# A change to a kernel

A Trainium2 kernel in Tile for eight cores. Each change is traced through the code before it is run; then its result is given, and at the end why.

## The inputs

From the reference program:

~~~python
kernel_name = 'mk_xattn_ffn_d1_seqx_r8_41d876'
~~~

The reference program's inputs, by name, type and shape, before any split over the cores:

~~~text
x: bfloat16 [4, 256, 256]
ctx_1024: bfloat16 [4, 256, 128]
L0_xattn_in_proj_w: bfloat16 [256, 128]
L0_xattn_conv_w: bfloat16 [256, 4]
L0_xattn_conv_b: bfloat16 [256]
L0_xattn_x_proj_w: bfloat16 [40, 256]
L0_xattn_dt_proj_w: bfloat16 [256, 8]
L0_xattn_dt_proj_b: bfloat16 [256]
L0_xattn_A_log: bfloat16 [256, 16]
L0_xattn_D: bfloat16 [256]
L0_ffn_wg: bfloat16 [8, 256]
L0_ffn_gate_w: bfloat16 [8, 256, 512]
L0_ffn_up_w: bfloat16 [8, 256, 512]
L0_ffn_down_w: bfloat16 [8, 512, 256]
L0_ffn_shared_gate_w: bfloat16 [256, 512]
L0_ffn_shared_up_w: bfloat16 [256, 512]
L0_ffn_shared_down_w: bfloat16 [512, 256]
~~~

## The kernel

This version passes the check below.

~~~python
import numpy as np
import ml_dtypes
import concourse.bass as bass
import concourse.tile as tile
from concourse import mybir
BF = mybir.dt.bfloat16
F32 = mybir.dt.float32
AF = mybir.ActivationFunctionType
ALU = mybir.AluOpType
GROUPS = [list(range(8))]
def input_shard_spec():
    return {
        "ctx_1024": (("core_b", "hbm"), None, None),
        "L0_xattn_dt_proj_w": ("core_a", None),
        "L0_xattn_dt_proj_b": ("core_a",),
        "L0_xattn_A_log": ("core_a", None),
        "L0_xattn_D": ("core_a",),
    }
def _consts():
    p = np.arange(128)
    m = np.arange(128)
    sel = (p[:, None, None] % 32 == 8 * np.arange(4)[None, :, None] + m[None, None, :] // 16)
    win = np.arange(248)[None, :] == 120 + m[:, None] // 16
    parts = [sel.reshape(128, 512), win]
    return np.concatenate([a.astype(np.float32) for a in parts], axis=1).astype(ml_dtypes.bfloat16)
def kernel(tc, ins, outs):
    nc = tc.nc
    x, ctx = ins["x"], ins["ctx_1024"]
    out = outs[0]
    c_sel = nc.inline_tensor(_consts(), name="kconst_b")
    with tc.sbuf_pool(name="c", bufs=1) as cp, tc.sbuf_pool(name="w", bufs=1) as wp, tc.sbuf_pool(
        name="s", bufs=1
    ) as sp, tc.psum_pool(name="pa", bufs=3) as pa, tc.psum_pool(name="pb", bufs=2) as pb, tc.psum_pool(
        name="pm", bufs=1
    ) as pm, tc.manual_schedule():
        body(tc, nc, ins, x, ctx, out, c_sel, cp, wp, sp, pa, pb, pm)
def body(tc, nc, ins, x, ctx, out, c_sel, cp, wp, sp, pa, pb, pm):
    V, S, G, T, Q = nc.vector, nc.scalar, nc.gpsimd, nc.tensor, nc.sync
    NU = 4
    cw = sp.tile([128, 2, 4], BF, name="cw")
    ipw = sp.tile([128, 2, 128], BF, name="ipw")
    ctxn = sp.tile([128, 2, 128], BF, name="ctxn")
    cvb = sp.tile([128, 2], BF, name="cvb")
    zr = sp.tile([128, 256], BF, name="zr")
    xk = [sp.tile([64, 256], BF, name=f"xk{c}") for c in range(2)]
    dtl = sp.tile([8, 256], BF, name="dtl")
    xbc = sp.tile([128, 2, 256], BF, name="xbc")
    dtw = sp.tile([128, 8], BF, name="dtw")
    alog = sp.tile([128, 16], BF, name="alog")
    dtb = sp.tile([128, 1], BF, name="dtb")
    dD = sp.tile([128, 1], BF, name="dD")
    wgn = sp.tile([8, 256], BF, name="wgn")
    csel = cp.tile([128, 760], BF, name="csel")
    ident = cp.tile([128, 128], BF, name="ident")
    id32 = cp.tile([128, 128], F32, name="id32")
    xpw = ins["L0_xattn_x_proj_w"]
    warm = cp.tile([128, 256], BF, name="warm")
    V.memset(warm[:], 0.0)
    S.preload_act_table_set("silu_and_others")
    Q.dma_start(out=cw[:], in_=ins["L0_xattn_conv_w"].rearrange("(k p) d -> p k d", p=128))
    Q.dma_start(out=ipw[:], in_=ins["L0_xattn_in_proj_w"].rearrange("(k p) d -> p k d", p=128))
    Q.dma_start(out=ctxn[:], in_=ctx[0].rearrange("(k p) d -> p k d", p=128))
    Q.dma_start(out=dtl[:], in_=xpw[0:8, :])
    for i in range(2):
        Q.dma_start(
            out=xbc[:, i, :], in_=xpw[8 + 16 * i : 24 + 16 * i, :].unsqueeze(0).to_broadcast([8, 16, 256])
        )
    Q.dma_start(out=csel[:], in_=c_sel[:, :])
    Q.dma_start(out=wgn[:], in_=ins["L0_ffn_wg"][:, :])
    pid = Q.partition_id()
    Q.dma_start(out=zr[:], in_=x.rearrange("b l c -> (b l) c")[bass.ds((pid % 4) * 256 + (pid // 4) * 128, 128), :])
    for c in range(2):
        Q.dma_start(out=xk[c][:], in_=x[:, bass.ds(pid * 16 + 128 * c, 16), :])
    G.memset(ident[:], 0.0)
    G.affine_select(
        out=ident[:], in_=ident[:], compare_op=ALU.not_equal, fill=1.0, base=0, pattern=[[-1, 128]],
        channel_multiplier=1,
    )
    G.dma_start(out=cvb[:], in_=ins["L0_xattn_conv_b"].rearrange("(k p) -> p k", p=128))
    G.dma_start(out=dtw[:], in_=ins["L0_xattn_dt_proj_w"][:, :])
    G.dma_start(out=dtb[:], in_=ins["L0_xattn_dt_proj_b"][:].unsqueeze(1))
    G.dma_start(out=alog[:], in_=ins["L0_xattn_A_log"][:, :])
    G.dma_start(out=dD[:], in_=ins["L0_xattn_D"][:].unsqueeze(1))
    sel = csel[:, 0:512]
    win = csel[:, 512:760]
    gw = wp.tile([128, 9, 2, 512], BF, name="gw")
    uw = wp.tile([128, 9, 2, 512], BF, name="uw")
    dw = wp.tile([128, 9, 4, 256], BF, name="dw")
    def load(t, n, pat, e0, e1):
        if e0 == 8:
            Q.dma_start(out=t[:, 8], in_=ins[f"L0_ffn_shared_{n}_w"].rearrange(pat[2:], p=128))
        else:
            Q.dma_start(out=t[:, e0:e1], in_=ins[f"L0_ffn_{n}_w"][e0:e1].rearrange(pat, p=128))
    GP, DP = "e (k p) i -> p e k i", "e (k p) i -> p e k i"
    GP1, DP1 = "  (k p) i -> p k i", "  (k p) i -> p k i"
    load(gw, "gate", GP1, 8, 9)
    load(uw, "up", GP1, 8, 9)
    for e in range(0, 8, 2):
        load(gw, "gate", GP, e, e + 2)
    for e in range(0, 6, 2):
        load(uw, "up", GP, e, e + 2)
    pwm = pm.tile([128, 256], F32, name="pwm", tag="po")
    def keep_warm(n):
        for _ in range(n):
            T.matmul(pwm[:], lhsT=warm[:, 0:128], rhs=warm[:], start=True, stop=True)
    keep_warm(11)
    ctxT = sp.tile([128, 259], BF, name="ctxT")
    V.memset(ctxT[:, 0:3], 0.0)
    dA = [[sp.tile([128, 4, 130], F32, name=f"dA{c}{q}") for q in range(NU)] for c in range(2)]
    dBu = [[sp.tile([128, 4, 130], BF, name=f"dBu{c}{q}") for q in range(NU)] for c in range(2)]
    hs = [[sp.tile([128, 4, 130], F32, name=f"hs{c}{q}") for q in range(NU)] for c in range(2)]
    hc = [[sp.tile([128, 4, 128], BF, name=f"hc{c}{q}") for q in range(NU)] for c in range(2)]
    dub = [[sp.tile([128, 4, 128], BF, name=f"dub{c}{q}") for q in range(NU)] for c in range(2)]
    eps = cp.tile([128, 1], F32, name="eps")
    nhalf = cp.tile([128, 1], F32, name="nhalf")
    V.memset(eps[:], 1e-5)
    V.memset(nhalf[:], -0.5)
    for c in range(2):
        for q in range(NU):
            V.memset(dA[c][q][:, :, 0:2], 0.0)
            V.memset(dBu[c][q][:, :, 0:2], 0.0)
    vpid = V.partition_id()
    h = vpid // 4
    V.tensor_copy(id32[:], ident[:])
    cw32 = sp.tile([128, 4], F32, name="cw32")
    diag = sp.tile([128, 2, 4, 128], BF, name="diag")
    wk = sp.tile([128, 2, 4, 128], BF, name="wk")
    V.tensor_copy(cw32[:], cw[:, 1, :])
    for i, k in ((0, 0), (0, 1), (0, 2), (0, 3), (1, 0)):
        V.tensor_scalar(
            out=diag[:, i, k, :], in0=ident[:], scalar1=cw[:, i, k : k + 1], scalar2=None, op0=ALU.mult
        )
    for k in range(1, 4):
        S.activation(diag[:, 1, k, :], ident[:], AF.Copy, scale=cw32[:, k : k + 1])
    pw = [pa.tile([128, 512], F32, name="pw", tag="a") for _ in range(2)]
    T.matmul(pw[0][:], lhsT=ipw[:, 0, :], rhs=diag[:, 0].rearrange("p k e -> p (k e)"), start=True, stop=True)
    pt = pb.tile([128, 2, 128], BF, name="pt", tag="b")
    for i in range(2):
        T.transpose(pt[:, i, :], ctxn[:, i, :], ident[:])
    keep_warm(1)
    T.matmul(pw[1][:], lhsT=ipw[:, 1, :], rhs=diag[:, 1].rearrange("p k e -> p (k e)"), start=True, stop=True)
    ptd = pb.tile([8, 128], BF, name="ptd", tag="b")
    T.transpose(ptd[:], dtw[:], ident[:])
    wkf = wk[:].rearrange("p a k e -> p a (k e)")
    V.tensor_copy(wkf[:, 0, 0:256], pw[0][:, 0:256])
    S.copy(wkf[:, 0, 256:512], pw[0][:, 256:512])
    V.tensor_copy(ctxT[:, 3:259], pt[:].rearrange("p k d -> p (k d)"))
    S.copy(wkf[:, 1, 0:256], pw[1][:, 0:256])
    V.tensor_copy(wkf[:, 1, 256:512], pw[1][:, 256:512])
    dtwT = sp.tile([8, 128], BF, name="dtwT")
    V.tensor_copy(dtwT[:], ptd[:])
    pu = pa.tile([128, 2, 256], F32, name="pu", tag="a")
    for i in range(2):
        for k in range(4):
            T.matmul(pu[:, i, :], lhsT=wk[:, i, k, :], rhs=ctxT[:, k : k + 256], start=(k == 0), stop=(k == 3))
    u = sp.tile([128, 2, 256], BF, name="u")
    for i in range(2):
        S.activation(u[:, i, :], pu[:, i, :], AF.Silu, bias=cvb[:, i : i + 1])
    S.preload_act_table_set("natural_log_exp_and_others")
    zst = sp.tile([128, 6], F32, name="zst")
    zmv = sp.tile([128, 2], F32, name="zmv")
    V.bn_stats(zst[:], zr[:])
    V.bn_aggr(zmv[:], zst[:])
    zve = sp.tile([128, 1], F32, name="zve")
    zrs = sp.tile([128, 1], F32, name="zrs")
    G.tensor_tensor(zve[:], zmv[:, 1:2], eps[:], op=ALU.add)
    G.tensor_tensor(zrs[:], zve[:], nhalf[:], op=ALU.pow)
    pwd = pb.tile([128, 2, 128], F32, name="pwd", tag="b")
    for k in range(2):
        T.matmul(pwd[:, k, :], lhsT=dtl[:, k * 128 : (k + 1) * 128], rhs=dtwT[:], start=True, stop=True)
    ptb = pa.tile([128, 4, 128], BF, name="ptb", tag="a")
    for i in range(2):
        for k in range(2):
            T.transpose(ptb[:, 2 * i + k, :], xbc[:, i, k * 128 : (k + 1) * 128], ident[:])
    wdt = sp.tile([128, 2, 128], BF, name="wdt")
    V.tensor_copy(wdt[:], pwd[:])
    wbc = sp.tile([128, 2, 2, 128], BF, name="wbc")
    V.tensor_copy(wbc[:].rearrange("p a b c -> p (a b c)"), ptb[:].rearrange("p a b -> p (a b)"))
    A = sp.tile([128, 16], F32, name="A")
    S.activation(A[:], alog[:], AF.Exp)
    selA = sp.tile([128, 32, 16], BF, name="selA")
    um = sp.tile([128, 256], BF, name="um")
    pd = pb.tile([128, 256], F32, name="pd", tag="b")
    for k in range(2):
        T.matmul(pd[:], lhsT=wdt[:, k, :], rhs=u[:, k, :], start=(k == 0), stop=(k == 1))
    pbc = pa.tile([128, 2, 256], F32, name="pbc", tag="a")
    for i in range(2):
        for k in range(2):
            T.matmul(pbc[:, i, :], lhsT=wbc[:, i, k, :], rhs=u[:, k, :], start=(k == 0), stop=(k == 1))
    dm = sp.tile([128, 256], F32, name="dm")
    de = sp.tile([128, 256], F32, name="de")
    dl = sp.tile([128, 256], F32, name="dl")
    bc = sp.tile([128, 2, 256], BF, name="bc")
    delta = sp.tile([128, 256], BF, name="delta")
    du = sp.tile([128, 256], BF, name="du")
    CS = [slice(0, 128), slice(128, 256)]
    V.tensor_scalar(out=dm[:, CS[0]], in0=pd[:, CS[0]], scalar1=dtb[:], scalar2=40.0, op0=ALU.add, op1=ALU.min)
    V.tensor_copy(um[:], u[:].rearrange("p k l -> p (k l)")[:, bass.ds(h * 256, 256)])
    V.tensor_scalar(out=dm[:, CS[1]], in0=pd[:, CS[1]], scalar1=dtb[:], scalar2=40.0, op0=ALU.add, op1=ALU.min)
    S.activation(de[:, CS[0]], dm[:, CS[0]], AF.Exp)
    S.activation(dl[:, CS[0]], de[:, CS[0]], AF.Ln, bias=1.0)
    S.activation(de[:, CS[1]], dm[:, CS[1]], AF.Exp)
    S.activation(dl[:, CS[1]], de[:, CS[1]], AF.Ln, bias=1.0)
    V.tensor_tensor(
        selA[:], sel.rearrange("p (r n) -> p r n", n=16), A[:].unsqueeze(1).to_broadcast([128, 32, 16]), op=ALU.mult
    )
    V.tensor_copy(bc[:, 0, :], pbc[:, 0, :])
    S.copy(bc[:, 1, :], pbc[:, 1, :])
    for c in range(2):
        V.scalar_tensor_tensor(delta[:, CS[c]], pd[:, CS[c]], dtb[:], dl[:, CS[c]], op0=ALU.add, op1=ALU.max)
        V.tensor_tensor(du[:, CS[c]], delta[:, CS[c]], um[:, CS[c]], op=ALU.mult)
        if c == 0:
            zn = sp.tile([128, 256], F32, name="zn")
            V.tensor_scalar(out=zn[:], in0=zr[:], scalar1=zmv[:, 0:1], scalar2=zrs[:], op0=ALU.subtract, op1=ALU.mult)
    units = [(c, q) for c in range(2) for q in range(NU)]
    def feed(c, q):
        cs = CS[c]
        qs = slice(32 * q, 32 * q + 32)
        pA = pa.tile([128, 4, 128], F32, name="pA", tag="a")
        pB = pb.tile([128, 4, 128], F32, name="pB", tag="b")
        for r in range(4):
            T.matmul(
                pA[:, r, :], lhsT=selA[qs, 8 * r : 8 * r + 8, :].rearrange("p a n -> p (a n)"), rhs=delta[qs, cs],
                start=True, stop=True,
            )
        for r in range(4):
            T.matmul(pB[:, r, :], lhsT=sel[qs, 128 * r : 128 * r + 128], rhs=du[qs, cs], start=True, stop=True)
        S.activation(dA[c][q][:, :, 2:130], pA[:], AF.Exp, scale=-1.0)
        if (c, q) == (0, 0):
            dub[0][0] = pB
        else:
            S.copy(dub[c][q][:], pB[:])
    def drive(c, q):
        V.tensor_tensor(
            dBu[c][q][:, :, 2:130], dub[c][q][:],
            bc[:, 0, CS[c]].unsqueeze(1).to_broadcast([128, 4, 128]), op=ALU.mult,
        )
    def scan(c, q):
        V.tensor_tensor_scan(
            hs[c][q][:].rearrange("p a l -> p (a l)"), dA[c][q][:].rearrange("p a l -> p (a l)"),
            dBu[c][q][:].rearrange("p a l -> p (a l)"), 0.0, op0=ALU.mult, op1=ALU.add,
        )
    def readout(c, q):
        if c == 0:
            G.tensor_copy(dBu[1][q][:, :, 1:2], hs[0][q][:, :, 129:130])
        G.tensor_tensor(
            hc[c][q][:], hs[c][q][:, :, 2:130], bc[:, 1, CS[c]].unsqueeze(1).to_broadcast([128, 4, 128]), op=ALU.mult
        )
    pys = {}
    def fold(c, q):
        if q == 0:
            pys[c] = pm.tile([128, 128], F32, name="py", tag="py")
            T.matmul(pys[c][:], lhsT=diagD[:], rhs=um[:, CS[c]], start=True, stop=False)
        for r in range(4):
            g = 4 * q + r
            T.matmul(
                pys[c][:], lhsT=win[:, 120 - 8 * g : 248 - 8 * g], rhs=hc[c][q][:, r, :], start=False, stop=(g == 15)
            )
    X = [sp.tile([128, 8, 16], F32, name=f"X{c}") for c in range(2)]
    F = [sp.tile([128, 4, 256], BF, name=f"F{c}") for c in range(2)]
    sz = sp.tile([128, 256], F32, name="sz")
    diagD = sp.tile([128, 128], BF, name="diagD")
    yg = [sp.tile([128, 128], F32, name=f"yg{c}") for c in range(2)]
    def gate(c):
        V.tensor_tensor(yg[c][:], pys[c][:], sz[:, CS[c]], op=ALU.mult)
    def exchange(c):
        with tc.collective(replica_groups=GROUPS, shared_outs=[X[c][:]], sems=1) as cc:
            (rs,) = cc.sems
            n = cc.remote_dma_broadcast_einops(
                X[c][:], yg[c][:], remote_sem=rs, rearrange="R p (S a) -> S p R a"
            )
            cc.wait_inc(rs, n, acquire=[X[c][:]])
    feed(0, 0)
    drive(0, 0)
    feed(0, 1)
    scan(0, 0)
    G.tensor_scalar(out=diagD[:], in0=ident[:], scalar1=dD[:], scalar2=None, op0=ALU.mult)
    readout(0, 0)
    feed(0, 2)
    drive(0, 1)
    drive(0, 2)
    scan(0, 1)
    feed(0, 3)
    readout(0, 1)
    drive(0, 3)
    scan(0, 2)
    readout(0, 2)
    ze = sp.tile([128, 256], F32, name="ze")
    zl = sp.tile([128, 256], F32, name="zl")
    zs = sp.tile([128, 256], F32, name="zs")
    feed(1, 0)
    S.activation(ze[:], zn[:], AF.Exp, scale=-1.0)
    S.activation(zl[:], ze[:], AF.Ln, bias=1.0)
    S.activation(zs[:], zl[:], AF.Exp, scale=-1.0)
    G.tensor_tensor(sz[:], zn[:], zs[:], op=ALU.mult)
    fold(0, 0)
    scan(0, 3)
    readout(0, 3)
    feed(1, 1)
    fold(0, 1)
    fold(0, 2)
    drive(1, 0)
    scan(1, 0)
    drive(1, 1)
    feed(1, 2)
    pwg = pb.tile([128, 2, 8], BF, name="pwg", tag="b")
    for k in range(2):
        T.transpose(pwg[:, k, :], wgn[:, k * 128 : (k + 1) * 128], ident[0:8, 0:8])
    wgT = sp.tile([128, 2, 8], F32, name="wgT")
    fold(0, 3)
    gate(0)
    exchange(0)
    readout(1, 0)
    V.tensor_copy(wgT[:], pwg[:])
    feed(1, 3)
    st = {}
    def ln_stats(c):
        ptx = pm.tile([64, 256], F32, name="ptx", tag="misc")
        Xk = X[c][:].rearrange("p (k b) a -> p k (b a)", k=2)
        for k in range(2):
            cols = slice(128 * k, 128 * k + 128)
            T.matmul(ptx[:, cols], lhsT=ident[0:64, 0:64], rhs=xk[c][:, cols], start=True, stop=False)
            T.matmul(ptx[:, cols], lhsT=Xk[:, k, :], rhs=id32[:], start=False, stop=True)
        Xb = sp.tile([128, 2, 64], BF, name=f"Xb{c}")
        G.tensor_copy(Xb[:], Xk)
        if c == 0:
            G.memset(uw[0:1, 6, 0, 0:1], 0.0)
            load(uw, "up", GP, 6, 8)
            load(dw, "down", DP1, 8, 9)
            load(dw, "down", DP, 0, 2)
            load(dw, "down", DP, 2, 4)
        else:
            G.memset(dw[0:1, 4, 0, 0:1], 0.0)
            load(dw, "down", DP, 4, 6)
            load(dw, "down", DP, 6, 8)
        s6 = sp.tile([64, 6], F32, name=f"s6{c}")
        mv = sp.tile([64, 2], F32, name=f"mv{c}")
        V.bn_stats(s6[:], ptx[:])
        V.bn_aggr(mv[:], s6[:])
        rstd = sp.tile([64, 1], F32, name=f"rstd{c}")
        if c == 0:
            lv = sp.tile([64, 1], F32, name="lv")
            S.activation(lv[:], mv[:, 1:2], AF.Ln, bias=eps[0:64, :])
            S.activation(rstd[:], lv[:], AF.Exp, scale=-0.5)
            S.preload_act_table_set("silu_and_others")
        else:
            ve = sp.tile([64, 1], F32, name="ve")
            G.tensor_tensor(ve[:], mv[:, 1:2], eps[0:64, :], op=ALU.add)
            G.tensor_tensor(rstd[:], ve[:], nhalf[0:64, :], op=ALU.pow)
        st[c] = dict(ptx=ptx, Xb=Xb, mv=mv, rstd=rstd)
    def ln_apply(c):
        d = st[c]
        xt = sp.tile([64, 256], F32, name=f"xt{c}")
        V.tensor_scalar(
            out=xt[:], in0=d["ptx"][:], scalar1=d["mv"][:, 0:1], scalar2=d["rstd"][:], op0=ALU.subtract, op1=ALU.mult
        )
        pxh = pm.tile([128, 2, 64], F32, name="pxh", tag="misc")
        for k in range(2):
            T.transpose(pxh[:, k, :], xt[:, 128 * k : 128 * k + 128], id32[0:64, 0:64])
        d["xb"] = xb = sp.tile([128, 2, 64], BF, name=f"xb{c}")
        d["xh"] = xh = sp.tile([128, 2, 64], F32, name=f"xh{c}")
        V.tensor_copy(xb[:], pxh[:])
        S.copy(xh[:], pxh[:])
        d["xtb"] = xtb = sp.tile([64, 256], BF, name=f"xtb{c}")
        G.tensor_copy(xtb[:], xt[:])
    def logits(c):
        d = st[c]
        pl = pm.tile([64, 8], F32, name="pl", tag="misc")
        d["pl"] = pl
        for k in range(2):
            T.matmul(pl[:], lhsT=d["xh"][:, k, :], rhs=wgT[:, k, :], start=(k == 0), stop=(k == 1))
    def route(c):
        d = st[c]
        pl = d["pl"]
        lg = sp.tile([64, 8], F32, name=f"lg{c}")
        V.tensor_copy(lg[:], pl[:])
        m8 = sp.tile([64, 8], F32, name=f"m8{c}")
        V.max(m8[:], lg[:])
        nb = sp.tile([64, 1], F32, name=f"nb{c}")
        V.tensor_scalar(out=nb[:], in0=m8[:, 0:1], scalar1=m8[:, 1:2], scalar2=-0.5, op0=ALU.add, op1=ALU.mult)
        th = sp.tile([64, 8], F32, name=f"th{c}")
        S.activation(th[:], lg[:], AF.Tanh, bias=nb[:])
        mk = sp.tile([64, 8], F32, name=f"mk{c}")
        V.tensor_scalar(out=mk[:], in0=lg[:], scalar1=m8[:, 1:2], scalar2=0.5, op0=ALU.is_ge, op1=ALU.mult)
        we = sp.tile([64, 8], BF, name=f"we{c}")
        V.scalar_tensor_tensor(we[:], th[:], 1.0, mk[:], op0=ALU.add, op1=ALU.mult)
        wd = sp.tile([64, 8, 64], BF, name=f"wd{c}")
        d["wd"] = wd
        V.tensor_tensor(
            wd[:], ident[0:64, 0:64].unsqueeze(1).to_broadcast([64, 8, 64]),
            we[:].unsqueeze(2).to_broadcast([64, 8, 64]), op=ALU.mult,
        )
    def spread(c):
        d = st[c]
        d["xw"] = xw = sp.tile([128, 2, 8, 64], BF, name=f"xw{c}")
        for k in range(2):
            px = pb.tile([128, 8, 64], F32, name="px", tag="b")
            T.matmul(
                px[:].rearrange("p e t -> p (e t)"), lhsT=d["xtb"][:, 128 * k : 128 * k + 128],
                rhs=d["wd"][:].rearrange("p e t -> p (e t)"), start=True, stop=True,
            )
            if k == 0:
                S.copy(xw[:, k], px[:])
            else:
                V.tensor_copy(xw[:, k], px[:])
    SETS = ([8], [0, 1], [2, 3], [4, 5], [6, 7])
    def up(c, j, gate_side):
        d = st[c]
        es = SETS[j]
        ne = len(es)
        pool, tag, wt = (pa, "a", gw) if gate_side else (pb, "b", uw)
        p = pool.tile([128, 2, 4, 64], F32, name="ph", tag=tag)
        for i, e in enumerate(es):
            for f in range(4):
                for k in range(2):
                    xr = d["xb"][:, k, :] if gate_side or e == 8 else d["xw"][:, k, e, :]
                    T.matmul(
                        p[:, i, f, :], lhsT=wt[:, e, k, 128 * f : 128 * f + 128], rhs=xr, start=(k == 0), stop=(k == 1)
                    )
        if gate_side:
            d["sg", j] = sg = sp.tile([128, 2, 4, 64], BF, name=f"sg{c}{j}")
            S.activation(sg[:, 0:ne], p[:, 0:ne], AF.Silu)
        else:
            d["at", j] = at = sp.tile([128, 2, 4, 64], BF, name=f"at{c}{j}")
            V.tensor_tensor(at[:, 0:ne], d["sg", j][:, 0:ne], p[:, 0:ne], op=ALU.mult)
    def start_out(c):
        d = st[c]
        d["po"] = po = pm.tile([128, 128], F32, name="po", tag="po")
        for k in range(2):
            T.matmul(
                po[64 * k : 64 * k + 64, :], lhsT=d["Xb"][:, k, :], rhs=ident[:], start=True, stop=False,
                skip_group_check=True,
            )
            T.matmul(
                po[64 * k : 64 * k + 64, :], lhsT=ident[0:64, 0:64], rhs=xk[c][:, 128 * k : 128 * k + 128],
                start=False, stop=False, skip_group_check=True,
            )
    def down(c, j):
        d = st[c]
        po = d["po"]
        for i, e in enumerate(SETS[j]):
            for f in range(4):
                for k in range(2):
                    T.matmul(
                        po[64 * k : 64 * k + 64, :], lhsT=d["at", j][:, i, f, :],
                        rhs=dw[:, e, f, 128 * k : 128 * k + 128],
                        start=False, stop=(e == 7 and f == 3), skip_group_check=True,
                    )
    def finish(c):
        po = st[c]["po"]
        fo = sp.tile([128, 128], BF, name=f"fo{c}")
        V.tensor_copy(fo[:], po[:])
        with tc.collective(replica_groups=GROUPS, shared_outs=[F[c][:]], sems=1) as cc:
            (rs,) = cc.sems
            n = 0
            for k in range(2):
                n += cc.remote_dma_broadcast_einops(
                    F[c][:, :, 128 * k : 128 * k + 128], fo[64 * k : 64 * k + 64, :],
                    remote_sem=rs, repeat="R (b a) c -> S (R a) b c", sizes={"b": 4},
                )
            cc.wait_inc(rs, n, acquire=[F[c][:]])
        Q.dma_start(out=out[:, 128 * c : 128 * c + 128, :].rearrange("b p c -> p b c"), in_=F[c][:])
    scan(1, 1)
    fold(1, 0)
    keep_warm(6)
    drive(1, 2)
    readout(1, 1)
    scan(1, 2)
    drive(1, 3)
    ln_stats(0)
    readout(1, 2)
    fold(1, 1)
    keep_warm(6)
    scan(1, 3)
    readout(1, 3)
    ln_apply(0)
    up(0, 0, True)
    up(0, 0, False)
    logits(0)
    up(0, 1, True)
    route(0)
    fold(1, 2)
    up(0, 2, True)
    fold(1, 3)
    gate(1)
    exchange(1)
    spread(0)
    up(0, 3, True)
    up(0, 1, False)
    up(0, 4, True)
    up(0, 2, False)
    ln_stats(1)
    up(0, 3, False)
    up(0, 4, False)
    start_out(0)
    for j in range(2):
        down(0, j)
    ln_apply(1)
    for j in range(2, 4):
        down(0, j)
    logits(1)
    route(1)
    down(0, 4)
    finish(0)
    up(1, 0, True)
    up(1, 0, False)
    spread(1)
    up(1, 1, True)
    up(1, 2, True)
    up(1, 1, False)
    up(1, 3, True)
    up(1, 2, False)
    up(1, 4, True)
    up(1, 3, False)
    up(1, 4, False)
    start_out(1)
    for j in range(5):
        down(1, j)
    finish(1)
~~~

## The check

Each version is built for the chip and then run in the instruction-level simulator with its race detector on. The run must end, and the outputs must be finite and agree with the reference within bounds. A version can fail by a data race, a semaphore race, a deadlock, NaN or inf, wrong values, a read of memory that it has not written, or a refusal by the build. The simulator fills memory that was never written with NaN and refuses most reads of bytes that still belong to an earlier tile. Tile gives a tile its slot at its first write; tiles of one tag take their slots in the order in which the code first writes them, while other ready work may be reordered; a deadlock over slots is found when the kernel is built.

## Change 1, to the kernel above

~~~diff
--- before.py
+++ after.py
@@ -106,22 +106,19 @@
     keep_warm(11)
     ctxT = sp.tile([128, 259], BF, name="ctxT")
     V.memset(ctxT[:, 0:3], 0.0)
+    eps = cp.tile([128, 1], F32, name="eps")
+    nhalf = cp.tile([128, 1], F32, name="nhalf")
+    V.memset(eps[:], 1e-5)
+    V.memset(nhalf[:], -0.5)
     dA = [[sp.tile([128, 4, 130], F32, name=f"dA{c}{q}") for q in range(NU)] for c in range(2)]
     dBu = [[sp.tile([128, 4, 130], BF, name=f"dBu{c}{q}") for q in range(NU)] for c in range(2)]
     hs = [[sp.tile([128, 4, 130], F32, name=f"hs{c}{q}") for q in range(NU)] for c in range(2)]
     hc = [[sp.tile([128, 4, 128], BF, name=f"hc{c}{q}") for q in range(NU)] for c in range(2)]
     dub = [[sp.tile([128, 4, 128], BF, name=f"dub{c}{q}") for q in range(NU)] for c in range(2)]
-    eps = cp.tile([128, 1], F32, name="eps")
-    nhalf = cp.tile([128, 1], F32, name="nhalf")
-    V.memset(eps[:], 1e-5)
-    V.memset(nhalf[:], -0.5)
     for c in range(2):
         for q in range(NU):
             V.memset(dA[c][q][:, :, 0:2], 0.0)
             V.memset(dBu[c][q][:, :, 0:2], 0.0)
-    vpid = V.partition_id()
-    h = vpid // 4
-    V.tensor_copy(id32[:], ident[:])
     cw32 = sp.tile([128, 4], F32, name="cw32")
     diag = sp.tile([128, 2, 4, 128], BF, name="diag")
     wk = sp.tile([128, 2, 4, 128], BF, name="wk")
@@ -132,8 +129,11 @@
         )
     for k in range(1, 4):
         S.activation(diag[:, 1, k, :], ident[:], AF.Copy, scale=cw32[:, k : k + 1])
+    vpid = V.partition_id()
+    h = vpid // 4
     pw = [pa.tile([128, 512], F32, name="pw", tag="a") for _ in range(2)]
-    T.matmul(pw[0][:], lhsT=ipw[:, 0, :], rhs=diag[:, 0].rearrange("p k e -> p (k e)"), start=True, stop=True)
+    for k in range(4):
+        T.matmul(pw[0][:, 128 * k : 128 * k + 128], lhsT=ipw[:, 0, :], rhs=diag[:, 0, k], start=True, stop=True)
     pt = pb.tile([128, 2, 128], BF, name="pt", tag="b")
     for i in range(2):
         T.transpose(pt[:, i, :], ctxn[:, i, :], ident[:])
@@ -141,6 +141,10 @@
     T.matmul(pw[1][:], lhsT=ipw[:, 1, :], rhs=diag[:, 1].rearrange("p k e -> p (k e)"), start=True, stop=True)
     ptd = pb.tile([8, 128], BF, name="ptd", tag="b")
     T.transpose(ptd[:], dtw[:], ident[:])
+    ptb = pm.tile([128, 4, 128], BF, name="ptb", tag="py")
+    for i in range(2):
+        for k in range(2):
+            T.transpose(ptb[:, 2 * i + k, :], xbc[:, i, k * 128 : (k + 1) * 128], ident[:])
     wkf = wk[:].rearrange("p a k e -> p a (k e)")
     V.tensor_copy(wkf[:, 0, 0:256], pw[0][:, 0:256])
     S.copy(wkf[:, 0, 256:512], pw[0][:, 256:512])
@@ -149,33 +153,22 @@
     V.tensor_copy(wkf[:, 1, 256:512], pw[1][:, 256:512])
     dtwT = sp.tile([8, 128], BF, name="dtwT")
     V.tensor_copy(dtwT[:], ptd[:])
+    keep_warm(2)
     pu = pa.tile([128, 2, 256], F32, name="pu", tag="a")
     for i in range(2):
         for k in range(4):
             T.matmul(pu[:, i, :], lhsT=wk[:, i, k, :], rhs=ctxT[:, k : k + 256], start=(k == 0), stop=(k == 3))
+    pwd = pb.tile([128, 2, 128], F32, name="pwd", tag="b")
+    for k in range(2):
+        T.matmul(pwd[:, k, :], lhsT=dtl[:, k * 128 : (k + 1) * 128], rhs=dtwT[:], start=True, stop=True)
+    wdt = sp.tile([128, 2, 128], BF, name="wdt")
+    V.tensor_copy(wdt[:], pwd[:])
+    wbc = sp.tile([128, 2, 2, 128], BF, name="wbc")
+    V.tensor_copy(wbc[:].rearrange("p a b c -> p (a b c)"), ptb[:].rearrange("p a b -> p (a b)"))
     u = sp.tile([128, 2, 256], BF, name="u")
     for i in range(2):
         S.activation(u[:, i, :], pu[:, i, :], AF.Silu, bias=cvb[:, i : i + 1])
     S.preload_act_table_set("natural_log_exp_and_others")
-    zst = sp.tile([128, 6], F32, name="zst")
-    zmv = sp.tile([128, 2], F32, name="zmv")
-    V.bn_stats(zst[:], zr[:])
-    V.bn_aggr(zmv[:], zst[:])
-    zve = sp.tile([128, 1], F32, name="zve")
-    zrs = sp.tile([128, 1], F32, name="zrs")
-    G.tensor_tensor(zve[:], zmv[:, 1:2], eps[:], op=ALU.add)
-    G.tensor_tensor(zrs[:], zve[:], nhalf[:], op=ALU.pow)
-    pwd = pb.tile([128, 2, 128], F32, name="pwd", tag="b")
-    for k in range(2):
-        T.matmul(pwd[:, k, :], lhsT=dtl[:, k * 128 : (k + 1) * 128], rhs=dtwT[:], start=True, stop=True)
-    ptb = pa.tile([128, 4, 128], BF, name="ptb", tag="a")
-    for i in range(2):
-        for k in range(2):
-            T.transpose(ptb[:, 2 * i + k, :], xbc[:, i, k * 128 : (k + 1) * 128], ident[:])
-    wdt = sp.tile([128, 2, 128], BF, name="wdt")
-    V.tensor_copy(wdt[:], pwd[:])
-    wbc = sp.tile([128, 2, 2, 128], BF, name="wbc")
-    V.tensor_copy(wbc[:].rearrange("p a b c -> p (a b c)"), ptb[:].rearrange("p a b -> p (a b)"))
     A = sp.tile([128, 16], F32, name="A")
     S.activation(A[:], alog[:], AF.Exp)
     selA = sp.tile([128, 32, 16], BF, name="selA")
@@ -197,6 +190,13 @@
     V.tensor_scalar(out=dm[:, CS[0]], in0=pd[:, CS[0]], scalar1=dtb[:], scalar2=40.0, op0=ALU.add, op1=ALU.min)
     V.tensor_copy(um[:], u[:].rearrange("p k l -> p (k l)")[:, bass.ds(h * 256, 256)])
     V.tensor_scalar(out=dm[:, CS[1]], in0=pd[:, CS[1]], scalar1=dtb[:], scalar2=40.0, op0=ALU.add, op1=ALU.min)
+    zst = sp.tile([128, 6], F32, name="zst")
+    zmv = sp.tile([128, 2], F32, name="zmv")
+    zrs = sp.tile([128, 1], F32, name="zrs")
+    V.bn_stats(zst[:], zr[:])
+    V.bn_aggr(zmv[:], zst[:])
+    G.tensor_tensor(zrs[:], zmv[:, 1:2], eps[:], op=ALU.add)
+    G.tensor_tensor(zrs[:], zrs[:], nhalf[:], op=ALU.pow)
     S.activation(de[:, CS[0]], dm[:, CS[0]], AF.Exp)
     S.activation(dl[:, CS[0]], de[:, CS[0]], AF.Ln, bias=1.0)
     S.activation(de[:, CS[1]], dm[:, CS[1]], AF.Exp)
@@ -209,9 +209,6 @@
     for c in range(2):
         V.scalar_tensor_tensor(delta[:, CS[c]], pd[:, CS[c]], dtb[:], dl[:, CS[c]], op0=ALU.add, op1=ALU.max)
         V.tensor_tensor(du[:, CS[c]], delta[:, CS[c]], um[:, CS[c]], op=ALU.mult)
-        if c == 0:
-            zn = sp.tile([128, 256], F32, name="zn")
-            V.tensor_scalar(out=zn[:], in0=zr[:], scalar1=zmv[:, 0:1], scalar2=zrs[:], op0=ALU.subtract, op1=ALU.mult)
     units = [(c, q) for c in range(2) for q in range(NU)]
     def feed(c, q):
         cs = CS[c]
@@ -235,17 +232,22 @@
             dBu[c][q][:, :, 2:130], dub[c][q][:],
             bc[:, 0, CS[c]].unsqueeze(1).to_broadcast([128, 4, 128]), op=ALU.mult,
         )
-    def scan(c, q):
+    def scan(c, q, r0=0, r1=4):
         V.tensor_tensor_scan(
-            hs[c][q][:].rearrange("p a l -> p (a l)"), dA[c][q][:].rearrange("p a l -> p (a l)"),
-            dBu[c][q][:].rearrange("p a l -> p (a l)"), 0.0, op0=ALU.mult, op1=ALU.add,
-        )
-    def readout(c, q):
+            hs[c][q][:, r0:r1].rearrange("p a l -> p (a l)"), dA[c][q][:, r0:r1].rearrange("p a l -> p (a l)"),
+            dBu[c][q][:, r0:r1].rearrange("p a l -> p (a l)"), 0.0, op0=ALU.mult, op1=ALU.add,
+        )
+    def read(eng, c, q, r0, r1):
+        eng.tensor_tensor(
+            hc[c][q][:, r0:r1], hs[c][q][:, r0:r1, 2:130],
+            bc[:, 1, CS[c]].unsqueeze(1).to_broadcast([128, r1 - r0, 128]), op=ALU.mult,
+        )
+    def readout(c, q, nv=0):
+        if nv:
+            read(V, c, q, 4 - nv, 4)
+        read(G, c, q, 0, 4 - nv)
         if c == 0:
             G.tensor_copy(dBu[1][q][:, :, 1:2], hs[0][q][:, :, 129:130])
-        G.tensor_tensor(
-            hc[c][q][:], hs[c][q][:, :, 2:130], bc[:, 1, CS[c]].unsqueeze(1).to_broadcast([128, 4, 128]), op=ALU.mult
-        )
     pys = {}
     def fold(c, q):
         if q == 0:
@@ -274,6 +276,11 @@
     drive(0, 0)
     feed(0, 1)
     scan(0, 0)
+    zn = sp.tile([128, 256], F32, name="zn")
+    ze = sp.tile([128, 256], F32, name="ze")
+    zl = sp.tile([128, 256], F32, name="zl")
+    zs = sp.tile([128, 256], F32, name="zs")
+    V.tensor_scalar(out=zn[:], in0=zr[:], scalar1=zmv[:, 0:1], scalar2=zrs[:], op0=ALU.subtract, op1=ALU.mult)
     G.tensor_scalar(out=diagD[:], in0=ident[:], scalar1=dD[:], scalar2=None, op0=ALU.mult)
     readout(0, 0)
     feed(0, 2)
@@ -284,43 +291,54 @@
     readout(0, 1)
     drive(0, 3)
     scan(0, 2)
-    readout(0, 2)
-    ze = sp.tile([128, 256], F32, name="ze")
-    zl = sp.tile([128, 256], F32, name="zl")
-    zs = sp.tile([128, 256], F32, name="zs")
-    feed(1, 0)
     S.activation(ze[:], zn[:], AF.Exp, scale=-1.0)
     S.activation(zl[:], ze[:], AF.Ln, bias=1.0)
     S.activation(zs[:], zl[:], AF.Exp, scale=-1.0)
-    G.tensor_tensor(sz[:], zn[:], zs[:], op=ALU.mult)
+    readout(0, 2)
     fold(0, 0)
+    feed(1, 0)
     scan(0, 3)
-    readout(0, 3)
+    readout(0, 3, 2)
+    fold(0, 1)
     feed(1, 1)
-    fold(0, 1)
+    V.tensor_tensor(sz[:, 0:128], zn[:, 0:128], zs[:, 0:128], op=ALU.mult)
+    drive(1, 0)
     fold(0, 2)
-    drive(1, 0)
-    scan(1, 0)
+    feed(1, 2)
+    scan(1, 0, 0, 2)
+    fold(0, 3)
+    gate(0)
+    exchange(0)
+    scan(1, 0, 2, 4)
+    readout(1, 0)
     drive(1, 1)
-    feed(1, 2)
     pwg = pb.tile([128, 2, 8], BF, name="pwg", tag="b")
     for k in range(2):
         T.transpose(pwg[:, k, :], wgn[:, k * 128 : (k + 1) * 128], ident[0:8, 0:8])
     wgT = sp.tile([128, 2, 8], F32, name="wgT")
-    fold(0, 3)
-    gate(0)
-    exchange(0)
-    readout(1, 0)
+    scan(1, 1)
     V.tensor_copy(wgT[:], pwg[:])
+    V.tensor_copy(id32[:], ident[:])
     feed(1, 3)
+    S.preload_act_table_set("silu_and_others")
     st = {}
     def ln_stats(c):
         ptx = pm.tile([64, 256], F32, name="ptx", tag="misc")
         Xk = X[c][:].rearrange("p (k b) a -> p k (b a)", k=2)
         for k in range(2):
             cols = slice(128 * k, 128 * k + 128)
-            T.matmul(ptx[:, cols], lhsT=ident[0:64, 0:64], rhs=xk[c][:, cols], start=True, stop=False)
-            T.matmul(ptx[:, cols], lhsT=Xk[:, k, :], rhs=id32[:], start=False, stop=True)
+            T.matmul(ptx[:, cols], lhsT=Xk[:, k, :], rhs=id32[:], is_transpose=True, start=True, stop=False)
+            T.matmul(ptx[:, cols], lhsT=ident[0:64, 0:64], rhs=xk[c][:, cols], start=False, stop=True)
+        s6 = sp.tile([64, 6], F32, name=f"s6{c}")
+        mv = sp.tile([64, 2], F32, name=f"mv{c}")
+        V.bn_stats(s6[:], ptx[:])
+        V.bn_aggr(mv[:], s6[:])
+        rstd = sp.tile([64, 1], F32, name=f"rstd{c}")
+        G.tensor_tensor(rstd[:], mv[:, 1:2], eps[0:64, :], op=ALU.add)
+        G.tensor_tensor(rstd[:], rstd[:], nhalf[0:64, :], op=ALU.pow)
+        st[c] = dict(ptx=ptx, Xk=Xk, mv=mv, rstd=rstd)
+    def residual(c):
+        Xk = st[c]["Xk"]
         Xb = sp.tile([128, 2, 64], BF, name=f"Xb{c}")
         G.tensor_copy(Xb[:], Xk)
         if c == 0:
@@ -333,30 +351,21 @@
             G.memset(dw[0:1, 4, 0, 0:1], 0.0)
             load(dw, "down", DP, 4, 6)
             load(dw, "down", DP, 6, 8)
-        s6 = sp.tile([64, 6], F32, name=f"s6{c}")
-        mv = sp.tile([64, 2], F32, name=f"mv{c}")
-        V.bn_stats(s6[:], ptx[:])
-        V.bn_aggr(mv[:], s6[:])
-        rstd = sp.tile([64, 1], F32, name=f"rstd{c}")
-        if c == 0:
-            lv = sp.tile([64, 1], F32, name="lv")
-            S.activation(lv[:], mv[:, 1:2], AF.Ln, bias=eps[0:64, :])
-            S.activation(rstd[:], lv[:], AF.Exp, scale=-0.5)
-            S.preload_act_table_set("silu_and_others")
-        else:
-            ve = sp.tile([64, 1], F32, name="ve")
-            G.tensor_tensor(ve[:], mv[:, 1:2], eps[0:64, :], op=ALU.add)
-            G.tensor_tensor(rstd[:], ve[:], nhalf[0:64, :], op=ALU.pow)
-        st[c] = dict(ptx=ptx, Xb=Xb, mv=mv, rstd=rstd)
+        st[c]["Xb"] = Xb
     def ln_apply(c):
         d = st[c]
         xt = sp.tile([64, 256], F32, name=f"xt{c}")
         V.tensor_scalar(
             out=xt[:], in0=d["ptx"][:], scalar1=d["mv"][:, 0:1], scalar2=d["rstd"][:], op0=ALU.subtract, op1=ALU.mult
         )
+        st[c]["xt"] = xt
         pxh = pm.tile([128, 2, 64], F32, name="pxh", tag="misc")
         for k in range(2):
             T.transpose(pxh[:, k, :], xt[:, 128 * k : 128 * k + 128], id32[0:64, 0:64])
+        st[c]["pxh"] = pxh
+    def ln_copy(c):
+        d = st[c]
+        xt, pxh = d["xt"], d["pxh"]
         d["xb"] = xb = sp.tile([128, 2, 64], BF, name=f"xb{c}")
         d["xh"] = xh = sp.tile([128, 2, 64], F32, name=f"xh{c}")
         V.tensor_copy(xb[:], pxh[:])
@@ -369,7 +378,7 @@
         d["pl"] = pl
         for k in range(2):
             T.matmul(pl[:], lhsT=d["xh"][:, k, :], rhs=wgT[:, k, :], start=(k == 0), stop=(k == 1))
-    def route(c):
+    def route_a(c):
         d = st[c]
         pl = d["pl"]
         lg = sp.tile([64, 8], F32, name=f"lg{c}")
@@ -380,6 +389,10 @@
         V.tensor_scalar(out=nb[:], in0=m8[:, 0:1], scalar1=m8[:, 1:2], scalar2=-0.5, op0=ALU.add, op1=ALU.mult)
         th = sp.tile([64, 8], F32, name=f"th{c}")
         S.activation(th[:], lg[:], AF.Tanh, bias=nb[:])
+        d.update(lg=lg, m8=m8, th=th)
+    def route_b(c):
+        d = st[c]
+        lg, m8, th = d["lg"], d["m8"], d["th"]
         mk = sp.tile([64, 8], F32, name=f"mk{c}")
         V.tensor_scalar(out=mk[:], in0=lg[:], scalar1=m8[:, 1:2], scalar2=0.5, op0=ALU.is_ge, op1=ALU.mult)
         we = sp.tile([64, 8], BF, name=f"we{c}")
@@ -460,26 +473,32 @@
                 )
             cc.wait_inc(rs, n, acquire=[F[c][:]])
         Q.dma_start(out=out[:, 128 * c : 128 * c + 128, :].rearrange("b p c -> p b c"), in_=F[c][:])
-    scan(1, 1)
-    fold(1, 0)
-    keep_warm(6)
     drive(1, 2)
     readout(1, 1)
+    fold(1, 0)
+    keep_warm(4)
     scan(1, 2)
-    drive(1, 3)
     ln_stats(0)
     readout(1, 2)
+    residual(0)
+    keep_warm(4)
+    drive(1, 3)
     fold(1, 1)
-    keep_warm(6)
-    scan(1, 3)
-    readout(1, 3)
+    keep_warm(3)
     ln_apply(0)
+    scan(1, 3, 0, 1)
+    ln_copy(0)
+    scan(1, 3, 1, 2)
     up(0, 0, True)
+    logits(0)
+    scan(1, 3, 2, 3)
     up(0, 0, False)
-    logits(0)
+    route_a(0)
+    scan(1, 3, 3, 4)
     up(0, 1, True)
-    route(0)
     fold(1, 2)
+    readout(1, 3, 3)
+    route_b(0)
     up(0, 2, True)
     fold(1, 3)
     gate(1)
@@ -489,17 +508,20 @@
     up(0, 1, False)
     up(0, 4, True)
     up(0, 2, False)
+    up(0, 3, False)
     ln_stats(1)
-    up(0, 3, False)
+    residual(1)
     up(0, 4, False)
     start_out(0)
     for j in range(2):
         down(0, j)
     ln_apply(1)
+    ln_copy(1)
     for j in range(2, 4):
         down(0, j)
     logits(1)
-    route(1)
+    route_a(1)
+    route_b(1)
     down(0, 4)
     finish(0)
     up(1, 0, True)
~~~

### Trace

1. The hunks in order.
- `eps` and `nhalf` memsets move up. `vpid`/`h` and the `id32` copy leave their old place.
- `vpid`/`h` return after the `diag` activations. The `pw[0]` matmul becomes four 128-column matmuls.
- `ptb` moves from pool `pa` tag "a" to `pm` tag "py", [128,4,128] BF.
- `keep_warm(2)` is added. `pwd`, `wdt` and `wbc` move ahead of `u`. `zst`, `zmv` and `zrs` move after `dm`, and `zve` disappears into an in-place `zrs`.
- `zn` leaves the `delta` loop and returns after `scan(0, 0)`.
- `scan` takes rows r0:r1. `readout` is split between V and G.
- The z chain and the main order change. `sz[:]` on G becomes `sz[:, 0:128]` on V. `id32` is now copied after `scan(1, 1)`. The silu table preload moves.
- `ln_stats` uses `is_transpose=True` first and the `xk` matmul second. `residual`, `ln_copy`, `route_a` and `route_b` are split out.
- The final call order changes.

2. Early buffers. `pw[0][:, 128*k : 128*k+128]` covers columns 0, 128, 256 and 384 onward, 512 fp32 in one bank. Each piece has start and stop and nothing accumulates across them, so a later start clearing the bank's bits leaves the data alone. `h` is first used in the `um` copy, after `vpid`. `eps` and `nhalf` are written long before `zrs`. These close.

3. Does `ptb` in tag "py" add a bank or block a slot? It takes 4*128*2 = 1024 bytes, within one bank. Tags of `pm` are po, py and misc, one slot each: 3 + 3 (`pa`) + 2 (`pb`) = 8 banks, the whole PSUM. `ptb` is last read by the `wbc` copy, ahead of `fold(0, 0)`, which first writes `pys[0]`. `pys[0]` is last read by `gate(0)`, ahead of `fold(1, 0)`. It closes.

4. Tag "a" now runs pw, pw, pu, pbc, then the feeds; `pbc` takes the slot of `pw[0]`, whose readers are the two `wkf[:, 0, ...]` copies, issued earlier. Tag "b" runs pt, ptd, pwd, pd. `pwd` needs `pt` gone (the `ctxT` copy comes earlier), and `pd` needs `ptd` gone (the `dtwT` copy). No cycle.

5. `zrs` in place: G writes it with the add, then reads and rewrites it with pow, a dependency on one tile that Tile tracks. `zn` reads `zmv` and `zrs` after both. It closes.

6. Split scans. Rows are 130 wide with `dA[..., 0:2]` = 0, so at each row start the state becomes 0*state + dBu[0] = 0, then 0*0 + dBu[1] = the carry. Starting at row 2 with initial 0.0 gives the same as running on. For (1,0) the pieces are 0:2 and 2:4, and for (1,3) 0:1, 1:2, 2:3 and 3:4. All four rows are covered and `readout(1, 0)` and `readout(1, 3, 3)` follow the last piece.

7. Split readout. `readout(0, 3, 2)`: V rows 2:4, G rows 0:2. `readout(1, 3, 3)`: V rows 1:4, G row 0:1. With nv=0, G does 0:4. `fold` reads all four rows of `hc`, each written. The carry into `dBu[1][q][:, :, 1:2]` is written in `readout(0, q)`, before `scan(1, q)` for every q. All operands are SBUF and G already ran this mult on these tiles before the change, so G is legal.

8. The z chain. `ze`, `zl` and `zs` are full 256 columns on S. Then `V.tensor_tensor(sz[:, 0:128], zn[:, 0:128], zs[:, 0:128], op=ALU.mult)` writes columns 0 to 127. The old `G.tensor_tensor(sz[:], ...)` is removed. Who writes columns 128 to 255? The reader is unchanged: `V.tensor_tensor(yg[c][:], pys[c][:], sz[:, CS[c]], op=ALU.mult)` with CS[1] = slice(128, 256). For c=0 the read is 0:128, written. For c=1 it is 128:256. From the `sz` write to `gate(1)` the calls are drives, folds, feeds, scans, readouts, the `wgT` and `id32` copies, `ln_stats(0)`, `residual(0)`, `ln_apply(0)`, `ln_copy(0)`, `logits(0)`, `route_a(0)`, `route_b(0)`, `up`s and `keep_warm`; none names `sz`. The tile has its own name in `sp` with bufs=1, so no loop trip or alias fills it. `gate(1)` reads 128 columns on 128 partitions that no instruction writes, on every schedule.

9. Consequence: the unwritten fp32 words hold the simulator's NaN. The product makes `yg[1]` NaN, `exchange(1)` would broadcast it into `X[1]`, and `ln_stats(1)` and the second half of the output would take it. The first fault is the read itself.

10. `ln_stats`: the transpose writes fp32 from fp32 `Xk` ([128,64]) with `id32`. The Trainium skill's PSUM page states that an fp32 PE transpose sets the has_written bit on its outputs, unlike the 2-byte form, so the `xk` matmul with start=False adds. For k=1 the start clears the bank's bits after group k=0 has ended; its data stays. `id32` is copied before the first call. It closes.

11. Tag "misc": ptx0 is freed by `xt` before `pxh` is written, `pxh` is freed in `ln_copy(0)` before `logits(0)` writes `pl`, and `pl` is freed by `lg` in `route_a(0)` before `ln_stats(1)`. Tag "b" after `feed(1, 2)`: pwg, whose reader `wgT` precedes the next user of that slot. Tag "po": the last `keep_warm(3)` precedes `start_out(0)`. No slot cycle.

12. Names and weights. `st[c]["Xb"]` is set by `residual` before `start_out`; `xt` and `pxh` are set in `ln_apply`, before `ln_copy`; `th`, `m8` and `lg` are set in `route_a`. `uw` 6:8 is loaded in `residual(0)`, ahead of `up(0, 4, False)`; `dw` 4:8 in `residual(1)`, ahead of `down(0, 3)`. With `rstd` now on G, S runs only Silu, Tanh and copies after the preload.

13. Weighing: steps 2 to 7 and 10 to 12 show no fault. Step 8 is certain on any schedule: `gate(1)` reads `sz[:, 128:256]`, never written. The forecast is a failure by a read of unwritten memory, with NaN as its visible form.

Verdict before the run: it reads memory that it has not written, or goes out of bounds (chance of passing: 3 in 100).

### Result

The version read memory that it had not written, or went out of bounds.

~~~text
concourse.bass_interp.WorkerFailure: Worker process crashed during simulation: 1 (exit code 1), 2 (exit code 1), 3 (exit code 1), 4 (exit code 1), 5 (exit code 1), 6 (exit code 1), 7 (exit code 1), 8 (exit code 1)
Worker 1 raised RuntimeError: Attempt to read data for sbuf tensor sz_346 (id: 92) accessed memory that's uninitialized
(The other workers' errors are in this exception's `raised`, and on stderr.)
~~~

## Trying a fix

Step 8 found it: the message's `sz_346` is the tile `sz`, whose columns 128 to 255 `gate(1)` reads though only `sz[:, 0:128]` is written. The repair must supply that half; placed on G, it keeps the change's short V product ahead of `gate(0)`.

~~~diff
--- before.py
+++ after.py
@@ -303,4 +303,5 @@
     feed(1, 1)
     V.tensor_tensor(sz[:, 0:128], zn[:, 0:128], zs[:, 0:128], op=ALU.mult)
+    G.tensor_tensor(sz[:, 128:256], zn[:, 128:256], zs[:, 128:256], op=ALU.mult)
     drive(1, 0)
     fold(0, 2)
~~~

The two products cover all 256 columns, and both operands are full-width and written earlier. `gate(1)` comes later and Tile orders its read after the G write. Every operand is in SBUF, no tile or PSUM slot is added, and G waits only on earlier work. The remaining risk is a fault hidden behind the first, chiefly the fp32 transpose that starts the sum in `ln_stats`; its bits should be set. Chance of passing: 90 in 100.

The patched version passed the check.

The run confirms that the missing half of `sz` was the fault and that nothing hidden behind it fails the check; the patched version was not run on a chip. The patch cures the fault: `gate(1)` now reads products of `zn` and `zs`. It keeps V's short product; its cost is that G computes the second half ahead of `exchange(0)` and `readout(1, 0)`. A full-width product on V would also mend it (not run).

## Why change 1 failed

The rule is the check's own: no read of memory that was not written. Before the change, one full-width product, `G.tensor_tensor(sz[:], zn[:], zs[:], op=ALU.mult)`, covered the slices of both `gate` calls.

A chip would be harmed too, by the code: whatever bytes lay there would multiply `pys[1]`, and `exchange(1)` would send a 16-column slice of the product to each core, from where it would reach the second half of each output (not run).

The trace in hindsight. The forecast was right, and step 8 decided it. Its list of calls is incomplete: it leaves out `gate(0)`, `exchange(0)`, the `pwg` transposes and the table preload, and its "none names `sz`" is false of `gate(0)`, which reads columns 0 to 127. None of these writes columns 128 to 255, so its conclusion stands. Step 9's spread of NaN through `yg[1]` and `X[1]` was not run, since the read was refused first. The patched version passes with the rest of the change intact, which settles in the simulator the doubts of steps 3 to 7 and 10 to 12: the `ptb` slot, the split scans and readouts, and the transpose followed by an accumulating matmul. For the chip, that pass settles nothing.

To carry over. When a full-tile write is narrowed to a slice or moved in pieces, list every reader's slice, for each loop or call argument, and find a write covering it before the read.
